# Embedding gathers, two-layer field-interaction network and MLP score for 512 samples

A Trainium2 kernel in raw Bass, and a series of changes to it. Each change is traced through the code, then its result is given.

The batch of 512 is cut into four tiles of 128 samples and each tile into eight units of four embedding columns. The pool engine gathers embedding rows, ACT permutes them into `x`, PE transposes one unit of `x`, and SP sends the result `xt` through `xt_dram` to build the row operands whose pairwise products DVE forms for the first layer. Per unit PE issues 32 second-layer steps into six PSUM banks; DVE scales and accumulates the even steps, ACT scales the odd steps into `scaled`, and the pool engine adds those up. Apart from unit 0's, each unit's first layer is prepared while the preceding unit's second layer runs, and a three-layer MLP follows at the end. All order between engines, and between a DMA and its consumers, comes from counted semaphores whose wait values in the loops are computed from the loop indices.

## The inputs

The reference program's inputs, by name, type and shape:

~~~text
dense_ctx: float32 [512, 16]
ids: int32 [512, 32]
tbl_0: float32 [1250, 32]
tbl_1: float32 [1250, 32]
tbl_2: float32 [1250, 32]
tbl_3: float32 [125000, 32]
tbl_4: float32 [12500, 32]
tbl_5: float32 [1250, 32]
tbl_6: float32 [1000, 32]
tbl_7: float32 [12500, 32]
tbl_8: float32 [1250, 32]
tbl_9: float32 [1000, 32]
tbl_10: float32 [1250, 32]
tbl_11: float32 [125000, 32]
tbl_12: float32 [125000, 32]
tbl_13: float32 [1250, 32]
tbl_14: float32 [1250, 32]
tbl_15: float32 [1000, 32]
tbl_16: float32 [125000, 32]
tbl_17: float32 [125000, 32]
tbl_18: float32 [1250, 32]
tbl_19: float32 [1000, 32]
tbl_20: float32 [1250, 32]
tbl_21: float32 [1000, 32]
tbl_22: float32 [1000, 32]
tbl_23: float32 [12500, 32]
tbl_24: float32 [125000, 32]
tbl_25: float32 [1250, 32]
tbl_26: float32 [12500, 32]
tbl_27: float32 [1250, 32]
tbl_28: float32 [125000, 32]
tbl_29: float32 [1000, 32]
tbl_30: float32 [1000, 32]
tbl_31: float32 [1250, 32]
W_top1: float32 [272, 512]
b_top1: float32 [512]
W_top2: float32 [512, 256]
b_top2: float32 [256]
W_top3: float32 [256, 1]
L0_rec_filter_0: float32 [1, 1024, 128]
L0_rec_filter_1: float32 [1, 4096, 128]
~~~

## The kernel

This version passes the check below.

~~~python
import numpy as np
import concourse.bass as bass
from concourse import mybir
from contextlib import ExitStack
P = 128
BATCH, FIELDS, COLS, FEATS = 512, 32, 32, 128
BT = BATCH // P
J = 4
UPT = COLS // J
UNITS = BT * UPT
W = J * P
REP = P // FIELDS
CHUNKS = (FIELDS // 2) // REP
HB = 4
SPT = FIELDS // HB
STEPS = J * SPT
SUMS = 2
YB = 6
TR = 2 * J
ROWS = SPT // 2 * HB
MLP1, MLP2, DENSE = 512, 256, 16
AT_PERMUTE, AT_TRANSPOSE, AT_EVACUATE = 1, 4, 6
AT_FINISH, AT_PRODUCTS, AT_LAYER1 = 11, 16, 18
AT_HI5, AT_LO5, AT_HI, AT_LO = 22, 22, 26, 27
GATHERS = [5, 5, 5, 5, 4, 4, 4, 0]
MAC0, SCALED0, SUMS0, FINISHED0 = YB // 2 * HB, YB // 2, TR, 1
LOADS = REP + 1 + 1
def bank_before(q):
    n = UPT * STEPS
    return q - YB if q >= YB else max(x for x in range(n - YB, n) if x % YB == q) - n
def tower(nc, ids, tables, w1a, w1b, w1s, f1, eye, dense_t, wt1, bt1, wt2, bt2, wt3, out):
    f32, f32r, i32 = mybir.dt.float32, mybir.dt.float32r, mybir.dt.int32
    ALU, ACT, AX = mybir.AluOpType, mybir.ActivationFunctionType, mybir.AxisListType
    ctx = ExitStack()
    with ctx:
        def sb(name, shape, dt=f32):
            return ctx.enter_context(nc.sbuf_tensor(name, shape, dt))
        def sem(name):
            return ctx.enter_context(nc.semaphore(name))
        ids_all = sb("ids_all", [P, BT, FIELDS], i32)
        ids_next = sb("ids_next", [P, FIELDS], i32)
        rows = sb("rows", [P, FIELDS, COLS])
        x = sb("x", [P, UPT, J, FIELDS])
        ident = sb("ident", [P, P])
        xt = sb("xt", [P, P])
        xt_dram = nc.dram_tensor("xt_dram", (2 * FIELDS, J, P), f32, kind="Internal").ap()
        fa = sb("fa", [P, CHUNKS, FEATS])
        fb = sb("fb", [P, CHUNKS, FEATS])
        f0 = sb("f0", [P, CHUNKS, FEATS])
        f0s = sb("f0s", [P, FEATS])
        f0p = sb("f0p", [P, FEATS], f32r)
        a_rows = sb("a_rows", [P, W])
        b_rows = sb("b_rows", [P, CHUNKS, W])
        bs_rows = sb("bs_rows", [P, W])
        z = sb("z", [P, CHUNKS, W])
        zs = sb("zs", [P, W])
        zp = sb("zp", [P, W], f32r)
        f1_hi = sb("f1_hi", [P, FIELDS * FEATS], f32r)
        f1_lo = sb("f1_lo", [P, FIELDS * FEATS], f32r)
        cur_hi = sb("cur_hi", [P, 2, W], f32r)
        cur_lo = sb("cur_lo", [P, 2, W], f32r)
        acc = sb("acc", [P, 2, SUMS, J, FEATS])
        scaled = sb("scaled", [P, TR, ROWS, FEATS])
        sums = sb("sums", [P, 2, J, FEATS])
        total = sb("total", [P, J, FEATS])
        f1_raw = scaled[:, 0:2, :, :].rearrange("p t r n -> p (t r n)")
        z1 = sb("z1", [P, J, P])
        z2 = sb("z2", [P, J, FEATS])
        z1_all = sb("z1_all", [P, BT * P])
        z2_all = sb("z2_all", [P, BT + 1, FEATS])
        z2_t = sb("z2_t", [P, BATCH])
        dense_sb = sb("dense_sb", [DENSE, BATCH])
        wt1_sb = sb("wt1_sb", [P, 2, MLP1])
        wt1_d = sb("wt1_d", [DENSE, MLP1])
        wt2_sb = sb("wt2_sb", [P, MLP1 // P, MLP2])
        wt3_sb = sb("wt3_sb", [P, MLP2 // P])
        bt1_sb = sb("bt1_sb", [P, MLP1 // P])
        bt2_sb = sb("bt2_sb", [P, MLP2 // P])
        h1 = scaled[:, 0, :, :].rearrange("p r n -> p (r n)")
        h2 = scaled[:, 1, 0:8, :].rearrange("p r n -> p (r n)")
        y_row = sb("y_row", [1, BATCH])
        y_ps = [ctx.enter_context(nc.psum_tensor(f"y_ps{i}", [P, HB, FEATS], f32)) for i in range(YB)]
        cur_ps = ctx.enter_context(nc.psum_tensor("cur_ps", [P, W], f32))
        xt_ps = ctx.enter_context(nc.psum_tensor("xt_ps", [P, W], f32))
        ids_in = sem("ids_in")
        eye_in = sem("eye_in")
        f0_in = sem("f0_in")
        f1_in = sem("f1_in")
        mlp_in = sem("mlp_in")
        f0_folded = sem("f0_folded")
        f0_parted = sem("f0_parted")
        f1_hi_done = sem("f1_hi_done")
        f1_split = sem("f1_split")
        ids_staged = sem("ids_staged")
        gathered = sem("gathered")
        permuted = sem("permuted")
        transposed = sem("transposed")
        xt_ready = sem("xt_ready")
        xt_stored = sem("xt_stored")
        ab_loaded = sem("ab_loaded")
        products = sem("products")
        hi5_done = sem("hi5_done")
        lo5_done = sem("lo5_done")
        cur_done = sem("cur_done")
        hi_done = sem("hi_done")
        lo_done = sem("lo_done")
        z1_added = sem("z1_added")
        z1_reduced = sem("z1_reduced")
        y_ready = sem("y_ready")
        macs = sem("macs")
        scaled_done = sem("scaled_done")
        pool_chain = sem("pool_chain")
        sums_done = sem("sums_done")
        finish_chain = sem("finish_chain")
        finished = sem("finished")
        z2_reduced = sem("z2_reduced")
        cleared = sem("cleared")
        z2t_ready = sem("z2t_ready")
        z2t_copied = sem("z2t_copied")
        h1_ready = sem("h1_ready")
        h1_done = sem("h1_done")
        h2_ready = sem("h2_ready")
        h2_done = sem("h2_done")
        row_ready = sem("row_ready")
        row_copied = sem("row_copied")
        out_stored = sem("out_stored")
        block = ctx.enter_context(nc.Block())
        def batch_tiles(engine, body):
            with engine.Fori(0, BT - 1) as t:
                body(t, False)
            body(BT - 1, True)
        @block.sync
        def _(sp):
            sp.dma_start(ids_all[:, :, :], ids.rearrange("(t p) f -> p t f", p=P)).then_inc(ids_in, 16)
            sp.dma_start(ident[:, :], eye).then_inc(eye_in, 16)
            sp.dma_start(fa[:, :, :], w1a).then_inc(f0_in, 16)
            sp.dma_start(fb[:, :, :], w1b).then_inc(f0_in, 16)
            sp.dma_start(f0s[:, :], w1s).then_inc(f0_in, 16)
            sp.dma_start(f1_raw.rearrange("m (h n) -> m h n", n=FEATS),
                         f1.rearrange("(h m) n -> m h n", m=FEATS)).then_inc(f1_in, 16)
            sp.dma_start(wt1_sb[:, :, :], wt1[0:2 * P, :].rearrange("(k p) n -> p k n", p=P)).then_inc(mlp_in, 16)
            sp.dma_start(wt1_d[:, :], wt1[2 * P:2 * P + DENSE, :]).then_inc(mlp_in, 16)
            sp.dma_start(wt2_sb[:, :, :], wt2.rearrange("(k p) n -> p k n", p=P)).then_inc(mlp_in, 16)
            sp.dma_start(wt3_sb[:, :], wt3).then_inc(mlp_in, 16)
            sp.dma_start(bt1_sb[:, :], bt1).then_inc(mlp_in, 16)
            sp.dma_start(bt2_sb[:, :], bt2).then_inc(mlp_in, 16)
            sp.dma_start(dense_sb[:, :], dense_t).then_inc(mlp_in, 16)
            def spread(unit):
                first = isinstance(unit, int)
                here, stored, read, made = [v if first else sp.to_reg(v) for v in (
                    unit + 1, unit * (16 * 2 * J) + 16 * 2 * J, unit * (16 * LOADS), unit * (CHUNKS + 1))]
                if not first:
                    sp.wait_ge(ab_loaded, read)
                sp.wait_ge(xt_ready, here)
                for half in range(2):
                    for j in range(J):
                        sp.dma_start(xt_dram[half * FIELDS:(half + 1) * FIELDS, j, :],
                                     xt[j * FIELDS:(j + 1) * FIELDS, :]).then_inc(xt_stored, 16)
                if not first:
                    sp.wait_ge(products, made)
                sp.wait_ge(xt_stored, stored)
                for r in range(REP):
                    part = slice(r * FIELDS, (r + 1) * FIELDS)
                    src = xt_dram[r:r + FIELDS, :, :]
                    rotated = bass.AP(src.tensor, src.offset, [[W, FIELDS], [REP * W, CHUNKS], [1, W]])
                    sp.dma_start(b_rows[part, :, :], rotated).then_inc(ab_loaded, 16)
                for dst, at in ((a_rows, 0), (bs_rows, FIELDS // 2)):
                    src = xt_dram[at:at + FIELDS, :, :]
                    repeated = bass.AP(src.tensor, src.offset, [[0, REP], [W, FIELDS], [1, W]])
                    sp.dma_start(dst[:, :], repeated).then_inc(ab_loaded, 16)
            spread(0)
            with sp.Fori(1, UNITS) as unit:
                spread(unit)
            sp.wait_ge(row_copied, 1)
            sp.dma_start(out.rearrange("b o -> o b"), y_row[:, :]).then_inc(out_stored, 16)
            sp.wait_ge(out_stored, 16)
        @block.gpsimd
        def _(pool):
            def gather(h, ids_tile):
                pool.indirect_dma_start(
                    out=rows[:, h, :], out_offset=None, in_=tables[h],
                    in_offset=bass.IndirectOffsetOnAxis(ap=ids_tile[:, h:h + 1], axis=0)).then_inc(gathered, 16)
            pool.wait_ge(ids_in, 16)
            for h in range(FIELDS):
                gather(h, ids_all[:, 0, :])
            nc.gpsimd.memset(sums[:, 1, :, :], 0.0).then_inc(sums_done, SUMS0)
            def add_up(unit, unit_even, j, staged=None):
                tile_no = unit * J + j
                ring = j if unit_even else J + j
                t = scaled[:, ring, :, :]
                if staged is not None:
                    pool.wait_ge(ids_staged, staged)
                pool.wait_ge(scaled_done, unit * (STEPS // 2) + (SCALED0 + (j + 1) * SPT // 2))
                n, k = ROWS // 2, 0
                while n >= 2:
                    nc.gpsimd.tensor_tensor(t[:, 0:n, :], t[:, 0:n, :], t[:, n:2 * n, :],
                                            ALU.add).then_inc(pool_chain, 1)
                    k += 1
                    pool.wait_ge(pool_chain, tile_no * 3 + k)
                    n //= 2
                if j == 0:
                    pool.wait_ge(finished, unit + 1)
                nc.gpsimd.tensor_tensor(sums[:, 0 if unit_even else 1, j, :], t[:, 0, :], t[:, 1, :],
                                        ALU.add).then_inc(sums_done, 1)
            def body(t, last):
                h = 0
                for u in range(UPT):
                    unit = t * UPT + u
                    if u == 0 and not last:
                        pool.wait_ge(permuted, t * 2 + 2)
                        nc.gpsimd.tensor_copy(ids_next[:, :], ids_all[:, t + 1, :]).then_inc(ids_staged, 1)
                    for j in range(J):
                        add_up(unit, u % 2 == 0, j, t + 1 if u == 0 and j == 0 and not last else None)
                        if not last:
                            for _ in range((GATHERS[u] + J - 1 - j) // J):
                                gather(h, ids_next)
                                h += 1
            batch_tiles(pool, body)
        @block.tensor
        def _(pe):
            def transpose(unit, dg, need):
                pe.wait_ge(permuted, need)
                pe.wait_ge(xt_ready, unit + 0) if not isinstance(unit, int) or unit > 0 else None
                nc.tensor.transpose(xt_ps[:, 0:P], x[:, dg, :, :], ident[:, :]).then_inc(transposed, 1)
            def layer1(unit, c, first=False):
                if c == 0 and not first:
                    pe.wait_ge(z1_added, unit)
                    pe.wait_ge(lo_done, unit)
                    pe.wait_ge(hi_done, unit)
                if c < CHUNKS:
                    pe.wait_ge(products, unit * (CHUNKS + 1) + (c + 1))
                    nc.tensor.matmul(cur_ps[:, :], f0[:, c, :], z[:, c, :], start=(c == 0), stop=False)
                else:
                    pe.wait_ge(lo5_done, unit + 1)
                    nc.tensor.matmul(cur_ps[:, :], f0p[:, :], zp[:, :], start=False, stop=True).then_inc(cur_done, 1)
            pe.wait_ge(eye_in, 16)
            transpose(0, 0, 1)
            pe.wait_ge(f0_folded, 2)
            pe.wait_ge(f0_parted, 3)
            for c in range(CHUNKS + 1):
                layer1(0, c, first=True)
            pe.wait_ge(f1_split, 1)
            def body(t, last):
                for u in range(UPT):
                    unit = t * UPT + u
                    look = not (last and u == UPT - 1)
                    for q in range(STEPS):
                        j, c = q // SPT, q % SPT
                        step = u * STEPS + q
                        if look and q == AT_TRANSPOSE:
                            need = t * 2 + (1 if u < UPT - 2 else 2 if u == UPT - 2 else 3)
                            transpose(unit + 1, (u + 1) % UPT, need)
                        if look and AT_LAYER1 <= q < AT_LAYER1 + CHUNKS:
                            layer1(unit + 1, q - AT_LAYER1)
                        if look and q == AT_LO5 + 2:
                            layer1(unit + 1, CHUNKS)
                        if q == 0:
                            pe.wait_ge(hi_done, unit + 1)
                            pe.wait_ge(lo_done, unit + 1)
                        before = bank_before(step)
                        if step % 2 == 0:
                            pe.wait_ge(macs, t * (UPT * STEPS // 2 * HB) + (MAC0 + before // 2 * HB + HB))
                        else:
                            pe.wait_ge(scaled_done, t * (UPT * STEPS // 2) + (SCALED0 + (before + 1) // 2))
                        bank = y_ps[step % YB][:, :, :].rearrange("p h n -> p (h n)")
                        cols = slice(c * W, (c + 1) * W)
                        hi = cur_hi[:, u % 2, j * P:(j + 1) * P]
                        lo = cur_lo[:, u % 2, j * P:(j + 1) * P]
                        nc.tensor.matmul(bank, hi, f1_hi[:, cols], start=True, stop=False)
                        nc.tensor.matmul(bank, hi, f1_lo[:, cols], start=False, stop=False)
                        nc.tensor.matmul(bank, lo, f1_hi[:, cols], start=False, stop=True).then_inc(y_ready, 1)
            batch_tiles(pe, body)
            pe.wait_ge(z2_reduced, BT + 1)
            pe.wait_ge(xt_ready, UNITS)
            for t in range(BT):
                last = nc.tensor.transpose(xt_ps[:, t * P:(t + 1) * P], z2_all[:, t + 1, :], ident[:, :])
            last.then_inc(z2t_ready, 1)
            pe.wait_ge(mlp_in, 16 * 7)
            pe.wait_ge(macs, MAC0 + HB * UNITS * STEPS // 2)
            pe.wait_ge(scaled_done, SCALED0 + UNITS * STEPS // 2)
            pe.wait_ge(z1_reduced, BT)
            flat = [b[:, :, :].rearrange("p h n -> p (h n)") for b in y_ps]
            for m in range(MLP1 // P):
                cols = slice(m * P, (m + 1) * P)
                nc.tensor.matmul(flat[m], wt1_sb[:, 0, cols], z1_all[:, :], start=True, stop=False)
                nc.tensor.matmul(flat[m], wt1_d[:, cols], dense_sb[:, :], start=False, stop=False)
            pe.wait_ge(z2t_copied, 1)
            for m in range(MLP1 // P):
                cols = slice(m * P, (m + 1) * P)
                nc.tensor.matmul(flat[m], wt1_sb[:, 1, cols], z2_t[:, :], start=False, stop=True).then_inc(h1_ready, 1)
            for k in range(MLP1 // P):
                pe.wait_ge(h1_done, k + 1)
                for m in range(MLP2 // P):
                    last = nc.tensor.matmul(flat[4 + m], wt2_sb[:, k, m * P:(m + 1) * P], h1[:, k * BATCH:(k + 1) * BATCH],
                                            start=(k == 0), stop=(k == MLP1 // P - 1))
            last.then_inc(h2_ready, 1)
            for k in range(MLP2 // P):
                pe.wait_ge(h2_done, k + 1)
                last = nc.tensor.matmul(cur_ps[0:1, :], wt3_sb[:, k:k + 1], h2[:, k * BATCH:(k + 1) * BATCH],
                                        start=(k == 0), stop=(k == MLP2 // P - 1))
            last.then_inc(row_ready, 1)
        @block.scalar
        def _(act):
            def evacuate(unit, first=False):
                act.wait_ge(transposed, unit + 1)
                if not first:
                    act.wait_ge(xt_stored, unit * (16 * 2 * J))
                nc.scalar.copy(xt[:, :], xt_ps[:, 0:P]).then_inc(xt_ready, 1)
            def hi5(unit):
                act.wait_ge(products, unit * (CHUNKS + 1) + (CHUNKS + 1))
                nc.scalar.copy(zp[:, :], zs[:, :]).then_inc(hi5_done, 1)
            def hi(unit, parity):
                act.wait_ge(cur_done, unit + 1)
                nc.scalar.activation(cur_hi[:, parity, :], cur_ps[:, :], ACT.Relu).then_inc(hi_done, 1)
            def permute(a, b):
                nc.scalar.copy(x[:, a:b, :, :].rearrange("p g j h -> p (g j) h"),
                               rows[:, :, a * J:b * J].rearrange("p h d -> p d h")).then_inc(permuted, 1)
            act.preload_act_table(ACT.Relu)
            act.sem_inc(scaled_done, SCALED0)
            act.wait_ge(f1_in, 16)
            nc.scalar.copy(f1_hi[:, :], f1_raw).then_inc(f1_hi_done, 1)
            act.wait_ge(gathered, 16 * FIELDS)
            permute(0, UPT - 1)
            evacuate(0, first=True)
            hi5(0)
            hi(0, 0)
            def body(t, last):
                for u in range(UPT):
                    unit = t * UPT + u
                    look = not (last and u == UPT - 1)
                    for q in range(STEPS):
                        j, c = q // SPT, q % SPT
                        step = u * STEPS + q
                        if u == UPT - 1 and not last and q == AT_PERMUTE:
                            act.wait_ge(gathered, t * (16 * FIELDS) + 2 * 16 * FIELDS)
                            act.wait_ge(macs, unit * (STEPS // 2 * HB) + MAC0)
                            act.wait_ge(scaled_done, unit * (STEPS // 2) + SCALED0)
                            permute(0, UPT - 1)
                        if u == 0 and q == AT_PERMUTE:
                            act.wait_ge(macs, unit * (STEPS // 2 * HB) + MAC0)
                            act.wait_ge(scaled_done, unit * (STEPS // 2) + SCALED0)
                            permute(UPT - 1, UPT)
                        if look and q == AT_EVACUATE:
                            evacuate(unit + 1)
                        if look and q == AT_HI5:
                            hi5(unit + 1)
                        if look and q == AT_HI:
                            hi(unit + 1, (u + 1) % 2)
                        if q % 2 == 0:
                            continue
                        if c == 1:
                            act.wait_ge(sums_done, unit * J + (j + 1))
                        act.wait_ge(y_ready, t * (UPT * STEPS) + (step + 1))
                        for r in range(HB):
                            h = c * HB + r
                            last_mul = nc.scalar.mul(scaled[:, (u % 2) * J + j, c // 2 * HB + r, :],
                                                     y_ps[step % YB][:, r, :], x[:, u, j, h:h + 1])
                        last_mul.then_inc(scaled_done, 1)
            batch_tiles(act, body)
            act.wait_ge(z2t_ready, 1)
            nc.scalar.copy(z2_t[:, :], xt_ps[:, :]).then_inc(z2t_copied, 1)
            for m in range(MLP1 // P):
                act.wait_ge(h1_ready, m + 1)
                nc.scalar.activation(h1[:, m * BATCH:(m + 1) * BATCH], y_ps[m][:, :, :].rearrange("p h n -> p (h n)"),
                                     ACT.Relu, bias=bt1_sb[:, m:m + 1]).then_inc(h1_done, 1)
            for m in range(MLP2 // P):
                act.wait_ge(h2_ready, 1)
                nc.scalar.activation(h2[:, m * BATCH:(m + 1) * BATCH], y_ps[4 + m][:, :, :].rearrange("p h n -> p (h n)"),
                                     ACT.Relu, bias=bt2_sb[:, m:m + 1]).then_inc(h2_done, 1)
            act.wait_ge(row_ready, 1)
            nc.scalar.copy(y_row[:, :], cur_ps[0:1, :]).then_inc(row_copied, 1)
        @block.vector
        def _(dve):
            def product(unit, c):
                if c == 0:
                    dve.wait_ge(ab_loaded, unit * (16 * LOADS) + 16 * LOADS)
                out_, b_ = (z[:, c, :], b_rows[:, c, :]) if c < CHUNKS else (zs[:, :], bs_rows[:, :])
                nc.vector.tensor_tensor(out_, a_rows[:, :], b_, ALU.mult).then_inc(products, 1)
            def lo5(unit):
                half = slice(P // 2, P)
                dve.wait_ge(hi5_done, unit + 1)
                nc.vector.tensor_tensor(zp[half, :], zs[half, :], zp[half, :].bitcast(f32),
                                        ALU.subtract).then_inc(lo5_done, 1)
            def lo(unit, parity):
                dve.wait_ge(hi_done, unit + 1)
                nc.vector.scalar_tensor_tensor(cur_lo[:, parity, :], cur_ps[:, :], 0.0,
                                               cur_hi[:, parity, :].bitcast(f32), ALU.max,
                                               ALU.subtract).then_inc(lo_done, 1)
            def add_z1(unit, u, t):
                flat = z1[:, :, :].rearrange("p j b -> p (j b)")
                if u == 0:
                    nc.vector.tensor_scalar(flat, cur_ps[:, :], 0.0, None, ALU.max).then_inc(z1_added, 1)
                else:
                    dve.wait_ge(z1_added, unit)
                    nc.vector.scalar_tensor_tensor(flat, cur_ps[:, :], 0.0, flat, ALU.max, ALU.add).then_inc(z1_added, 1)
                if u == UPT - 1:
                    dve.wait_ge(z1_added, unit + 1)
                    nc.vector.tensor_reduce(z1_all[:, bass.ts(t, P)], z1[:, :, :].rearrange("p j b -> p b j"),
                                            AX.X, ALU.add).then_inc(z1_reduced, 1)
            def finish(unit, parity, u, part):
                if part == 0:
                    dve.wait_ge(macs, (unit + 1) * (STEPS // 2 * HB) + MAC0)
                    nc.vector.tensor_tensor(total[:, :, :], acc[:, parity, 0, :, :], acc[:, parity, 1, :, :],
                                            ALU.add).then_inc(finish_chain, 1)
                elif part == 1:
                    dve.wait_ge(sums_done, (unit + 1) * J + SUMS0)
                    dve.wait_ge(finish_chain, (unit + 1) * 2 + 1)
                    nc.vector.tensor_tensor(total[:, :, :], total[:, :, :], sums[:, parity, :, :],
                                            ALU.add).then_inc(finish_chain, 1)
                elif part == 2:
                    dve.wait_ge(finish_chain, (unit + 1) * 2 + 2)
                    if u == 0:
                        nc.vector.tensor_scalar(z2[:, :, :], total[:, :, :], 0.0, None, ALU.max).then_inc(finished, 1)
                    else:
                        dve.wait_ge(finished, (unit + 1) + FINISHED0)
                        nc.vector.scalar_tensor_tensor(z2[:, :, :], total[:, :, :], 0.0, z2[:, :, :],
                                                       ALU.max, ALU.add).then_inc(finished, 1)
            def reduce_z2(unit, slot):
                dve.wait_ge(finished, (unit + 1) + (FINISHED0 + 1))
                nc.vector.tensor_reduce(z2_all[:, slot, :], z2[:, :, :].rearrange("p j n -> p n j"),
                                        AX.X, ALU.add).then_inc(z2_reduced, 1)
            nc.vector.memset(acc[:, 1, :, :, :], 0.0).then_inc(macs, MAC0)
            nc.vector.memset(z2[:, :, :], 0.0).then_inc(finished, FINISHED0)
            dve.wait_ge(f0_in, 48)
            nc.vector.tensor_tensor(f0[:, :, :], fa[:, :, :], fb[:, :, :], ALU.add).then_inc(f0_folded, 1)
            nc.vector.tensor_copy(f0p[:, :], f0s[:, :]).then_inc(f0_parted, 1)
            dve.wait_ge(f0_folded, 1)
            nc.vector.tensor_copy(f0[0:FIELDS, 0, :], fa[0:FIELDS, 0, :]).then_inc(f0_folded, 1)
            dve.wait_ge(f0_parted, 1)
            for g in (1, 3):
                part = slice(g * FIELDS, (g + 1) * FIELDS)
                nc.vector.tensor_tensor(f0p[part, :], f0s[part, :], f0p[part, :].bitcast(f32),
                                        ALU.subtract).then_inc(f0_parted, 1)
            dve.wait_ge(f1_hi_done, 1)
            nc.vector.tensor_tensor(f1_lo[:, :], f1_raw, f1_hi[:, :].bitcast(f32), ALU.subtract).then_inc(f1_split, 1)
            for c in range(CHUNKS + 1):
                product(0, c)
            lo5(0)
            lo(0, 0)
            add_z1(0, 0, 0)
            def body(t, last):
                for u in range(UPT):
                    unit = t * UPT + u
                    look = not (last and u == UPT - 1)
                    for q in range(STEPS):
                        j, c = q // SPT, q % SPT
                        step = u * STEPS + q
                        if AT_FINISH <= q < AT_FINISH + 3:
                            finish(unit - 1, (u + 1) % 2, (u - 1) % UPT, q - AT_FINISH)
                        if u == 0 and q == AT_FINISH + 3:
                            reduce_z2(unit - 1, t)
                        if look and AT_PRODUCTS <= q <= AT_PRODUCTS + CHUNKS:
                            product(unit + 1, q - AT_PRODUCTS)
                        if look and q == AT_LO5 + 1:
                            lo5(unit + 1)
                        if look and q == AT_LO:
                            lo(unit + 1, (u + 1) % 2)
                        if look and q == AT_LO + 1:
                            add_z1(unit + 1, (u + 1) % UPT, t)
                        if q == 0:
                            dve.wait_ge(finished, unit + 1)
                        if q % 2 == 1:
                            continue
                        dve.wait_ge(y_ready, t * (UPT * STEPS) + (step + 1))
                        for r in range(HB):
                            h = c * HB + r
                            y, a, scalar = y_ps[step % YB][:, r, :], acc[:, u % 2, r % SUMS, j, :], x[:, u, j, h:h + 1]
                            if c == 0 and r < SUMS:
                                nc.vector.tensor_scalar(a, y, scalar, None, ALU.mult).then_inc(macs, 1)
                            else:
                                n = step // 2 * HB + r
                                dve.wait_ge(macs, t * (UPT * STEPS // 2 * HB) + (MAC0 + n - SUMS + 1))
                                nc.vector.scalar_tensor_tensor(a, y, scalar, a, ALU.mult, ALU.add).then_inc(macs, 1)
            batch_tiles(dve, body)
            for part in range(3):
                finish(UNITS - 1, (UNITS - 1) % 2, UPT - 1, part)
            reduce_z2(UNITS - 1, BT)
def kernel(**inputs):
    import numpy as _np
    import concourse.bacc as _bacc
    from concourse import mybir as _mybir
    from concourse.bass_utils import run_bass_kernel_spmd as _run
    nc = _bacc.Bacc("TRN2", target_bir_lowering=False, num_devices=1)
    arrays = {}
    def put(name, a):
        a = _np.ascontiguousarray(a)
        arrays[name] = a
        return nc.dram_tensor(name, a.shape, _mybir.dt.from_np(a.dtype), kind="ExternalInput").ap()
    i = _np.arange(FIELDS)
    s = REP * _np.arange(CHUNKS)[None, :, None] + _np.arange(REP)[:, None, None]
    k = (i[None, None, :] + s) % FIELDS
    pair_a = (i * FIELDS + k).transpose(0, 2, 1).reshape(P, CHUNKS)
    pair_b = (k * FIELDS + i).transpose(0, 2, 1).reshape(P, CHUNKS)
    pair_s = _np.tile(i * FIELDS + (i + FIELDS // 2) % FIELDS, REP)
    filter_0 = _np.asarray(inputs["L0_rec_filter_0"])[0]
    args = [
        put("ids", inputs["ids"]),
        [put(f"tbl_{h}", inputs[f"tbl_{h}"]) for h in range(FIELDS)],
        put("w1a", filter_0[pair_a]),
        put("w1b", filter_0[pair_b]),
        put("w1s", filter_0[pair_s]),
        put("f1", _np.asarray(inputs["L0_rec_filter_1"])[0]),
        put("eye", _np.eye(P, dtype=_np.float32)),
        put("dense_t", _np.asarray(inputs["dense_ctx"]).T),
        put("wt1", inputs["W_top1"]),
        put("bt1", _np.asarray(inputs["b_top1"]).reshape(MLP1 // P, P).T),
        put("wt2", inputs["W_top2"]),
        put("bt2", _np.asarray(inputs["b_top2"]).reshape(MLP2 // P, P).T),
        put("wt3", _np.asarray(inputs["W_top3"]).reshape(MLP2 // P, P).T),
    ]
    out = nc.dram_tensor("out", (BATCH, 1), _mybir.dt.float32, kind="ExternalOutput").ap()
    tower(nc, *args, out)
    r = _run(nc, [arrays], core_ids=[0])
    return r.results[0]["out"]
~~~

## The check

Each version is built for the chip and then run in the instruction-level simulator with its race detector on. The run must end, and the outputs must be finite and agree with the reference within bounds. A version can fail by a data race (a PSUM bank conflict among them), a semaphore race, a deadlock, NaN or inf, wrong values, a read of memory that it has not written, or a refusal by the build. The simulator fills memory that was never written with NaN and refuses most reads of bytes that still belong to an earlier tile.

## Change 1, to the kernel above

~~~diff
--- before.py
+++ after.py
@@ -145,20 +145,15 @@
             sp.dma_start(bt1_sb[:, :], bt1).then_inc(mlp_in, 16)
             sp.dma_start(bt2_sb[:, :], bt2).then_inc(mlp_in, 16)
             sp.dma_start(dense_sb[:, :], dense_t).then_inc(mlp_in, 16)
-            def spread(unit):
-                first = isinstance(unit, int)
-                here, stored, read, made = [v if first else sp.to_reg(v) for v in (
-                    unit + 1, unit * (16 * 2 * J) + 16 * 2 * J, unit * (16 * LOADS), unit * (CHUNKS + 1))]
-                if not first:
-                    sp.wait_ge(ab_loaded, read)
-                sp.wait_ge(xt_ready, here)
+            def spread(unit, first=False):
+                sp.wait_ge(xt_ready, unit + 1)
                 for half in range(2):
                     for j in range(J):
                         sp.dma_start(xt_dram[half * FIELDS:(half + 1) * FIELDS, j, :],
                                      xt[j * FIELDS:(j + 1) * FIELDS, :]).then_inc(xt_stored, 16)
+                sp.wait_ge(xt_stored, unit * (16 * 2 * J) + 16 * 2 * J)
                 if not first:
-                    sp.wait_ge(products, made)
-                sp.wait_ge(xt_stored, stored)
+                    sp.wait_ge(products, unit * (CHUNKS + 1))
                 for r in range(REP):
                     part = slice(r * FIELDS, (r + 1) * FIELDS)
                     src = xt_dram[r:r + FIELDS, :, :]
@@ -168,7 +163,8 @@
                     src = xt_dram[at:at + FIELDS, :, :]
                     repeated = bass.AP(src.tensor, src.offset, [[0, REP], [W, FIELDS], [1, W]])
                     sp.dma_start(dst[:, :], repeated).then_inc(ab_loaded, 16)
-            spread(0)
+                sp.wait_ge(ab_loaded, unit * (16 * LOADS) + 16 * LOADS)
+            spread(0, first=True)
             with sp.Fori(1, UNITS) as unit:
                 spread(unit)
             sp.wait_ge(row_copied, 1)
~~~

The change rewrites `spread` to pass its wait values as expressions rather than registers, swaps its `products` and `xt_stored` waits, and waits for `ab_loaded` at the end of each call. Two things are to be checked: whether the loads from `xt_dram` have landed before the next unit's stores overwrite it, and whether each wait inside `sp.Fori` asks for the count its unit reaches.

Each call issues `REP` + 2 = 6 loads of 16, so `ab_loaded` grows by 96 per unit. The new last line waits for `unit * (16 * LOADS) + 16 * LOADS`, that is 96 * (unit + 1), the full count of every load issued so far. The next call's stores to `xt_dram` come behind that wait on SP, so no load from `xt_dram` is pending when they overwrite it.

Inside `sp.Fori` the unit runs from 1 to 31. `xt_ready` gains one per `evacuate`, so unit + 1 is reached by this unit's copy. Eight stores add 128, so `unit * (16 * 2 * J) + 16 * 2 * J` is the exact total through this unit. `products` gains five per unit, and `unit * (CHUNKS + 1)` means that DVE has read the previous `a_rows`, `b_rows` and `bs_rows`; of SP's work those products need only loads that are already complete. Both swapped waits still precede the loads. Expressions of a loop variable serve as wait values elsewhere too, as in `pool.wait_ge(permuted, t * 2 + 2)`. Every wait is reachable and exact.

Verdict: it passes the check.

Result: the version passed the check.

## Change 2, to the kernel above

~~~diff
--- before.py
+++ after.py
@@ -334,11 +334,9 @@
                         if u == UPT - 1 and not last and q == AT_PERMUTE:
                             act.wait_ge(gathered, t * (16 * FIELDS) + 2 * 16 * FIELDS)
                             act.wait_ge(macs, unit * (STEPS // 2 * HB) + MAC0)
-                            act.wait_ge(scaled_done, unit * (STEPS // 2) + SCALED0)
                             permute(0, UPT - 1)
                         if u == 0 and q == AT_PERMUTE:
                             act.wait_ge(macs, unit * (STEPS // 2 * HB) + MAC0)
-                            act.wait_ge(scaled_done, unit * (STEPS // 2) + SCALED0)
                             permute(UPT - 1, UPT)
                         if look and q == AT_EVACUATE:
                             evacuate(unit + 1)
~~~

The change removes the `scaled_done` waits before both `permute` calls in ACT's loop and leaves the `macs` waits. Two things are to be checked: whether ACT's multiplications have finished reading `x[:, 0:UPT - 1]` before `permute(0, UPT - 1)` writes it, and whether those of the preceding batch tile have finished reading `x[:, UPT - 1:UPT]` before `permute(UPT - 1, UPT)` writes it.

`permute(0, UPT - 1)` at u = 7 keeps its `gathered` wait for all 32 gathers of the next tile. The pool engine issues the last of them after `add_up` for u = 6, j = 3, which waits for all 16 odd steps of that unit on `scaled_done`. ACT's reads of `x[:, 0:7]` are over there.

`permute(UPT - 1, UPT)` at u = 0 has no `gathered` wait; only `macs` is left, which counts DVE's work. In the preceding tile's u = 7, DVE last waits on ACT at q = 27, where `lo` needs `hi_done` from ACT's q = 26. ACT's own last wait there, `y_ready` for step 31, reaches back only to bank user 25, whose `scaled_done` PE awaited. No semaphore covers the multiplications at q = 27, 29 and 31, which read `x[:, 7, 3, h:h + 1]`. Back-to-back ACTIVATEs overlap, as the Trainium skill ("ScalarE: Activation LUTs") states. From the second tile on, the copy into `x[:, 7]` races with the reads that begin at q = 27.

Verdict: it fails with a data race.

Result: the version failed with a data race.

~~~text
RaceCondition: Single-core race (core 0)
WRITE(x) without proper synchronization with prior op READ(x) which is Activation instruction #532, but this WRITE is only synchronized with Activation instructions through #531.
Prior Instruction I-5443 : ACT Activation wait:S[y_ready]>=R[Activation_tmp_5440] out=[dt.float32@scaled_set+14848:[[16384, 128], [1, 128]]] in=[dt.float32@y_ps5_set:[[512, 128], [1, 128]], 0, dt.float32@x_set+1004:[[1024, 128], [1, 1]], 0] func=ActivationFunctionType.Identity 
Current Instruction I-4317 : ACT TensorCopy wait:S[macs]>=R[Activation_tmp_4314] out=[dt.float32@x_set+896:[[1024, 128], [1, 128]]] in=[dt.float32@rows_set+28:[[1024, 128], [1, 4], [32, 32]]]  update:S[permuted]++1
~~~

## Change 3, to the kernel above

~~~diff
--- before.py
+++ after.py
@@ -334,7 +334,6 @@
                         if u == UPT - 1 and not last and q == AT_PERMUTE:
                             act.wait_ge(gathered, t * (16 * FIELDS) + 2 * 16 * FIELDS)
                             act.wait_ge(macs, unit * (STEPS // 2 * HB) + MAC0)
-                            act.wait_ge(scaled_done, unit * (STEPS // 2) + SCALED0)
                             permute(0, UPT - 1)
                         if u == 0 and q == AT_PERMUTE:
                             act.wait_ge(macs, unit * (STEPS // 2 * HB) + MAC0)
~~~

The change removes the `scaled_done` wait before `permute(0, UPT - 1)` in ACT's loop and leaves the `gathered` and `macs` waits there. Two things are to be checked: whether the `macs` wait covers every read by DVE of the part of `x` being overwritten, and whether ACT's own multiplications have finished reading that part before `permute` writes it.

DVE adds to `macs` once per multiplication, four in each of 16 even steps, so 64 per unit on top of `MAC0` = 12. In unit 8t + 7 the wait asks for (8t + 7) * 64 + 12, the total through unit 8t + 6. DVE read slices 0 to 6 of `x` in units 8t to 8t + 6, so all of those reads are counted.

ACT's multiplications read the same slices in the same units. The `gathered` wait asks for t * 512 + 1024, which is 32 initial gathers and 32 more for each tile through this one, at 16 each. `GATHERS` sums to 32 and ends with 4 at u = 6 and 0 at u = 7, so the last gather is issued after `add_up` for u = 6, j = 3. That `add_up` waits for `scaled_done` at (8t + 6) * 16 + 3 + 16, which the sixteenth odd step of unit 8t + 6 completes. `gathered` cannot reach its count before ACT's last such read is over, so the write of `x[:, 0:7]` is ordered.

Verdict: it passes the check.

Result: the version passed the check.

## Change 4, to the kernel above

~~~diff
--- before.py
+++ after.py
@@ -304,7 +304,7 @@
             def evacuate(unit, first=False):
                 act.wait_ge(transposed, unit + 1)
                 if not first:
-                    act.wait_ge(xt_stored, unit * (16 * 2 * J))
+                    act.wait_ge(xt_stored, unit * 32)
                 nc.scalar.copy(xt[:, :], xt_ps[:, 0:P]).then_inc(xt_ready, 1)
             def hi5(unit):
                 act.wait_ge(products, unit * (CHUNKS + 1) + (CHUNKS + 1))
~~~

The change makes `evacuate` wait for `unit * 32` on `xt_stored` in place of `unit * (16 * 2 * J)`. Two things are to be checked: whether all eight stores that `spread` issued for the preceding unit have read `xt` before the copy overwrites it, and whether the `products` wait in the `hi5` call that precedes `evacuate` on ACT is met only after those stores complete.

The eight stores of a unit add 8 * 16 = 128 to `xt_stored`. For unit n, `evacuate` asks for n * 32: for n = 1 that is the count of two of the eight stores, and for larger n it is met by earlier units alone. This wait therefore does not protect `xt`. On ACT, however, `hi5(n - 1)` comes before `evacuate(n)`: `hi5(0)` before the loop, and each later one at q = 22 of the unit before.

`hi5(n - 1)` waits for `products` at n * 5. DVE posts the five products of unit n - 1 only after `ab_loaded` reaches n * 96, which needs all six loads of that unit. SP issues those loads behind `sp.wait_ge(xt_stored, stored)` with `stored` = n * 128, and the Trainium skill ("DMA: Bandwidth & Descriptors") says that a DMA's full 16 means all its data landed. The eight stores have thus read `xt` before the copy. The stores of unit n need `xt_ready` from that copy, so `xt_stored` rests at n * 128 and the weaker wait is met without ambiguity.

Verdict: it passes the check.

Result: the version passed the check.
